# A change to a kernel

A Trainium2 kernel in Tile for eight cores. Each change is traced through the code before it is run; then its result is given, and at the end why.

## The inputs

From the reference program:

~~~python
kernel_name = 'mk_adaln_ffn_d2_seqx_r4_a8d453'
~~~

The reference program's inputs, by name, type and shape, before any split over the cores:

~~~text
x: bfloat16 [16, 256, 256]
cond_1024: bfloat16 [16, 256]
L0_cond_router_W: bfloat16 [512, 8]
L0_cond_router_bias: bfloat16 [8]
L0_cond_w1: bfloat16 [256, 512]
L0_cond_w3: bfloat16 [256, 512]
L0_cond_w2: bfloat16 [512, 256]
L0_cond_W1e: bfloat16 [8, 256, 256]
L0_cond_W2e: bfloat16 [8, 256, 256]
L0_ffn_gamma: bfloat16 [256]
L0_ffn_beta: bfloat16 [256]
L0_ffn_w_q: bfloat16 [2048, 256]
L0_ffn_keys: bfloat16 [8, 64, 2, 128]
L0_ffn_key_in: bfloat16 [4096, 256]
L0_ffn_key_out: bfloat16 [4096, 256]
L1_cond_Wx: bfloat16 [256, 1024]
L1_cond_Wh: bfloat16 [256, 1024]
L1_cond_b: bfloat16 [1024]
L1_ffn_ln1_g: bfloat16 [256]
L1_ffn_ln1_b: bfloat16 [256]
L1_ffn_w_qkv: bfloat16 [256, 768]
L1_ffn_b_qkv: bfloat16 [768]
L1_ffn_w_o: bfloat16 [256, 256]
L1_ffn_b_o: bfloat16 [256]
L1_ffn_ln2_g: bfloat16 [256]
L1_ffn_ln2_b: bfloat16 [256]
L1_ffn_gate_w: bfloat16 [256, 8]
L1_ffn_gate_b: bfloat16 [8]
L1_ffn_W1: bfloat16 [8, 256, 1024]
L1_ffn_b1: bfloat16 [8, 1024]
L1_ffn_W2: bfloat16 [8, 1024, 256]
L1_ffn_b2: bfloat16 [8, 256]
~~~

## The kernel

This version passes the check below. Parts that the changes do not touch are left out, as marked.

~~~python
import concourse.bass as bass
import concourse.tile as tile
from concourse import mybir
from concourse.masks import make_identity
A = mybir.ActivationFunctionType
O = mybir.AluOpType
dt = mybir.dt
AX = mybir.AxisListType
F32, F16, BF = dt.float32, dt.float16, dt.bfloat16
RSQRT2 = 0.7071067811865476
def input_shard_spec():
    ax = ("core_a", "core_b", "hbm")
    return {"x": (ax, None, None), "cond_1024": (ax, None)}
def kernel(tc, ins, outs, dbg=None):
    nc = tc.nc
    out = outs[0]
    P = 128
    mm = nc.tensor.matmul
    V, S, G = nc.vector, nc.scalar, nc.gpsimd
    from contextlib import ExitStack
    es = ExitStack()
    with es:
        cp = es.enter_context(tc.sbuf_pool(name="const", bufs=1))
# ... lines 24 to 44 left out
        def load(name, src, shape, eng=None, pat=None, reg=None, **kw):
# ... lines 46 to 77 left out
        wh = load("wh", "L1_cond_Wh", [P, 2, 1024], pat="(k p) n -> p k n", p=P)
# ... lines 79 to 95 left out
        V.tensor_copy(out=idh[:], in_=idb[:])
# ... lines 97 to 102 left out
        V.tensor_copy(out=iota8[:], in_=io[:, 0:8])
        iota1 = cp.tile([P, 64], F16, name="iota1")
        V.tensor_copy(out=iota1[:], in_=io[:])
# ... lines 106 to 108 left out
        V.tensor_copy(out=selb[:], in_=idh[0:8, 0:8].unsqueeze(2).broadcast_to([8, 8, P]))
# ... lines 110 to 119 left out
        V.tensor_copy(out=cnd[:], in_=cps0[:].rearrange("p (s k) -> p k s", s=2))
        condB = cp.tile([P, 2, P], BF, name="condB")
        V.tensor_copy(out=condB[:].rearrange("p k (s t) -> p k s t", s=2),
                      in_=cnd[:].unsqueeze(3).broadcast_to([P, 2, 2, 64]))
# ... lines 124 to 151 left out
        V.tensor_tensor(out=rsel[:], in0=rs[:], in1=rbias[:].unsqueeze(1).broadcast_to([P, 4, 8]), op=O.add)
# ... lines 153 to 156 left out
        V.tensor_tensor(out=msk[:], in0=rsel[:], in1=rmx[:, :, 1:2].broadcast_to([P, 4, 8]), op=O.is_ge)
        rg = w1p.tile([P, 4, 8], F32, name="rg")
        V.tensor_tensor(out=rg[:], in0=rs[:], in1=msk[:], op=O.mult)
        den = w1p.tile([P, 4], F32, name="den")
        V.tensor_reduce(out=den[:], in_=rg[:], op=O.add, axis=AX.X)
        flag = w1p.tile([P, 4], F32, name="flag")
        V.tensor_scalar(out=flag[:], in0=den[:], scalar1=1e-9, scalar2=None, op0=O.is_gt)
        rcp = w1p.tile([P, 4], F32, name="rcp")
        V.tensor_scalar(out=rcp[:], in0=den[:], scalar1=1e-9, scalar2=None, op0=O.add)
        V.reciprocal(out=rcp[:], in_=rcp[:])
        V.tensor_tensor(out=rcp[:], in0=rcp[:], in1=flag[:], op=O.mult)
        V.tensor_scalar(out=flag[:], in0=flag[:], scalar1=-0.5, scalar2=0.5, op0=O.mult, op1=O.add)
        V.tensor_tensor(out=rg[:], in0=rg[:], in1=rcp[:].unsqueeze(2).broadcast_to([P, 4, 8]), op=O.mult)
        V.tensor_tensor(out=msk[:], in0=msk[:], in1=flag[:].unsqueeze(2).broadcast_to([P, 4, 8]), op=O.mult)
        comb = w1p.tile([P, 4, 8], F16, name="comb")
        V.tensor_tensor(out=comb[:], in0=rg[:], in1=msk[:], op=O.add)
        vecT = cp.tile([P, 80], F32, name="vecT")
# ... lines 174 to 202 left out
        V.tensor_copy(out=vecT[:], in_=vps[:])
# ... lines 204 to 224 left out
        def m_part(q):
            for kt in range(2):
                mp = big("mp", [P, 8, 64])
                for h in range(8):
                    mm(mp[:, h, :], lhsT=wq[:, q * 8 + h, 128 * kt:128 * kt + 128],
                       rhs=kyT[:, h, :].rearrange("p (k q) -> p q k", q=2)[:, q, :], start=True, stop=True)
                S.activation(M[:, kt, 512 * q:512 * q + 512], mp[:].rearrange("p a b -> p (a b)"), A.Copy)
        xc = cp.tile([P, 2, 512], F16, name="xc")
# ... lines 233 to 236 left out
        V.tensor_scalar(out=gam3[:], in0=vecT[:, 4:6], scalar1=1.0 / 3.0, scalar2=None, op0=O.mult)
        for m in range(2):
            y = big("yc")
            for k in range(4):
                mm(y[:], lhsT=w2[:, k, 128 * m:128 * m + 128], rhs=hsh[:, k, :], start=(k == 0), stop=False)
            for k in range(16):
                mm(y[:], lhsT=w2e[:, k, 128 * m:128 * m + 128], rhs=hex_[:, k, :], start=False, stop=(k == 15))
            V.bn_stats(out=st[:, m, :], in_=y[:])
            V.bn_aggr(out=mv[:, m, :], in_=st[:, m, :])
            S.activation(xcf[:, m, :], y[:], A.Copy)
            S.activation(xc[:, m, :], y[:], A.Copy, scale=1.0 / 3.0)
# ... lines 248 to 251 left out
        V.tensor_copy(out=mvs[:], in_=mv[:].rearrange("p a b -> p (a b)"))
# ... lines 253 to 259 left out
        def t1mm(c, g, n):
            gp = big("gp", [P, n, P])
            for j in range(n):
                l = n * g + j
                for k in range(2):
                    mm(gp[:, j, :], lhsT=kinT[:, k, 128 * l:128 * l + 128], rhs=xc[:, k, 128 * c:128 * c + 128], start=(k == 0), stop=(k == 1))
            return gp
        def t1tile(c, g0, g1):
            for g in range(g0, g1):
                S.activation(t1all[:, 4 * g:4 * g + 4, 128 * c:128 * c + 128], t1mm(c, g, 4)[:], A.Gelu)
        def t1_ops(ops, c):
            for g in range(16):
# ... lines 272 to 276 left out
                ops("PE", 430, f, [], [key])
                ops("ACT", 270, lambda K=K, er=er: S.activation(er[:], K["t"][:], A.Erf, scale=RSQRT2), [key], ["er%d" % (g % 2)])
                ops("DVE", 335, lambda K=K, er=er, g=g: V.scalar_tensor_tensor(out=t1all[:, 2 * g:2 * g + 2, 128 * c:128 * c + 128], in0=er[:], scalar=1.0, in1=K["t"][:], op0=O.add, op1=O.mult),
                    ["er%d" % (g % 2), key], ["t1%d.%d" % (c, g)])
        ms.__exit__(None, None, None)
        with tc.collective(replica_groups=[list(range(8))], shared_outs=[allmv[:]], sems=1) as cc:
            (recv,) = cc.sems
            cc.remote_dma_broadcast_einops(allmv[:], mvs[:], remote_sem=recv, repeat="R p f -> S p R f")
            cc.wait_inc(recv, 16, acquire=[allmv[:]])
        ms = tc.manual_schedule(engines={E_.PE, E_.Activation, E_.DVE, E_.Pool})
        ms.__enter__()
        mu = w1p.tile([P, 4], F32, name="mu")
        V.tensor_reduce(out=mu[:], in_=allmv[:].rearrange("p r f -> p f r"), op=O.add, axis=AX.X)
        dm = w1p.tile([P, 8, 4], F32, name="dm")
        V.scalar_tensor_tensor(out=dm[:], in0=allmv[:], scalar=8.0, in1=mu[:].unsqueeze(1).broadcast_to([P, 8, 4]), op0=O.mult, op1=O.subtract)
        V.tensor_tensor(out=dm[:], in0=dm[:], in1=dm[:], op=O.mult)
        vm = w1p.tile([P, 4], F32, name="vm")
        V.tensor_reduce(out=vm[:], in_=dm[:].rearrange("p r f -> p f r"), op=O.add, axis=AX.X)
        var = w1p.tile([P, 2], F32, name="var")
        V.scalar_tensor_tensor(out=var[:], in0=vm[:, 0:4:2], scalar=1.0 / 64.0, in1=mu[:, 1:4:2], op0=O.mult, op1=O.add)
        V.tensor_scalar(out=var[:], in0=var[:], scalar1=0.125 / 9.0, scalar2=1e-5, op0=O.mult, op1=O.add)
        bsc = w1p.tile([P, 2], F32, name="bsc")
        G.tensor_tensor(out=bsc[:], in0=var[:], in1=eps[:, 0:2], op=O.pow)
        V.tensor_tensor(out=bsc[:], in0=bsc[:], in1=gam3[:], op=O.mult)
        bof = w1p.tile([P, 2], F32, name="bof")
        V.tensor_tensor(out=bof[:], in0=mu[:, 0:4:2], in1=bsc[:], op=O.mult)
        V.scalar_tensor_tensor(out=bof[:], in0=bof[:], scalar=-0.125, in1=vecT[:, 6:8], op0=O.mult, op1=O.add)
        def xnpart(c0, c1, e_):
            for m in range(2):
                e_.tensor_scalar(out=xn[:, m, c0:c1], in0=xcf[:, m, c0:c1], scalar1=bsc[:, m:m + 1], scalar2=bof[:, m:m + 1], op0=O.mult, op1=O.add)
# ... lines 307 to 309 left out
        x1T = cp.tile([P, 2, 512], F16, name="x1T")
        xW = cp.tile([P, 4, 8, P], F16, name="xW")
        gm = [0, 1, 2, 3, 4, 5, 6, 7]
        assert R1[0] <= 65536 - 4608 - 512 and R2[0] <= mark and R2b[0] <= mark + 32768, (R1, R2, mark, R2b)
# ... lines 314 to 318 left out
        class Ops:
            def __init__(self):
                self.l = []
            def __call__(self, eng, cost, fn, r=(), w=(), nb=-1):
                self.l.append([eng, cost, fn, tuple(r), tuple(w), nb])
            def run(self, a=0, b=None):
                for o_ in self.l[a:b]:
                    o_[2]()
        nhead = {}
        def peer_ops(c, parts):
            ops = Ops()
# ... lines 330 to 349 left out
            for q in range(2):
                for k in range(2):
                    def f(q=q, k=k):
                        if k == 0:
                            alloc("sp.%d" % q)
                        mm(K["sp.%d" % q][:], lhsT=xn[:, k, cs], rhs=M[:, k, 512 * q:512 * q + 512], start=(k == 0), stop=(k == 1))
                    ops("PE", 430, f, [], [u + "ps.sp%d" % q])
            for q in range(2):
                for h in range(8):
                    ops("DVE", 133, lambda q=q, h=h: V.max(out=sv[:, q, h, :], in_=K["sp.%d" % q][:, 64 * h:64 * h + 64]),
                        [u + "ps.sp%d" % q], ["sv%d%d" % (q, h)])
                for h in range(8):
                    ops("DVE", 137, lambda q=q, h=h: V.max_index(out=si[:, q, h, :], in_max=sv[:, q, h, :], in_values=K["sp.%d" % q][:, 64 * h:64 * h + 64]),
                        [u + "ps.sp%d" % q, "sv%d%d" % (q, h)], ["si%d%d" % (q, h)])
            for g in range(4):
                hs = slice(2 * g, 2 * g + 2)
                ops("DVE", 202, lambda hs=hs: V.tensor_tensor(out=gr[:, hs], in0=sv[:, 0, hs].unsqueeze(3).broadcast_to([P, 2, 8, 8]),
                                                              in1=sv[:, 1, hs].unsqueeze(2).broadcast_to([P, 2, 8, 8]), op=O.add),
                    ["sv%d%d" % (q, h) for q in range(2) for h in range(2 * g, 2 * g + 2)], ["gr%d" % g])
            for h in range(8):
                ops("DVE", 133, lambda h=h: V.max(out=tv[:, h, :], in_=grf[:, h, :]), ["gr%d" % (h // 2)], ["tv%d" % h])
            for h in range(8):
                ops("DVE", 137, lambda h=h: V.max_index(out=ti[:, h, :], in_max=tv[:, h, :], in_values=grf[:, h, :]),
                    ["gr%d" % (h // 2), "tv%d" % h], ["ti%d" % h])
# ... lines 374 to 376 left out
            ops("DVE", 140, lambda: V.tensor_tensor(out=td[:], in0=tv[:], in1=tv[:, :, 0:1].broadcast_to([P, 8, 8]), op=O.subtract), tvs, ["td"])
            ops("DVE", 100, lambda: V.tensor_scalar(out=ab[:, 0, :], in0=tif, scalar1=3, scalar2=None, op0=O.logical_shift_right), tis, ["ab0"])
            ops("DVE", 100, lambda: V.tensor_scalar(out=ab[:, 1, :], in0=tif, scalar1=7, scalar2=None, op0=O.bitwise_and), tis, ["ab1"])
            ops("ACT", 150, lambda: S.activation(e0[:], td[:], A.Tanh, scale=0.5), ["td"], ["e0"])
            nhead["th"] = len(ops.l)
            ops("DVE", 190, lambda: V.tensor_copy(out=sif[:], in_=si[:]), ["si%d%d" % (q, h) for q in range(2) for h in range(8)], ["sif"])
            for q in range(2):
                for g in range(4):
                    ops("DVE", 202, lambda q=q, g=g: V.tensor_tensor(
                        out=oh[:, q, 2 * g:2 * g + 2].rearrange("p h j a -> p (h j) a"),
                        in0=ab[:, q, 16 * g:16 * g + 16].unsqueeze(2).broadcast_to([P, 16, 8]),
                        in1=iota8[:].unsqueeze(1).broadcast_to([P, 16, 8]), op=O.is_equal), ["ab%d" % q], ["oh%d%d" % (q, g)])
            for q in range(2):
                for g in range(4):
                    ops("Pool", 330, lambda q=q, g=g: G.tensor_tensor(
                        out=oh[:, q, 2 * g:2 * g + 2], in0=oh[:, q, 2 * g:2 * g + 2],
                        in1=sif[:, q, 2 * g:2 * g + 2].unsqueeze(2).broadcast_to([P, 2, 8, 8]), op=O.mult),
                        ["sif", "oh%d%d" % (q, g)], ["oh%d%d" % (q, g)])
            ops("DVE", 105, lambda: V.tensor_scalar(out=e1[:], in0=e0[:], scalar1=-1.0, scalar2=1.0, op0=O.mult, op1=O.add), ["e0"], ["e1"])
            for g in range(2):
                ops("DVE", 270, lambda g=g: V.reciprocal(out=e1[:, 4 * g:4 * g + 4], in_=e1[:, 4 * g:4 * g + 4]), ["e1"], ["e1r%d" % g])
            ops("DVE", 135, lambda: V.scalar_tensor_tensor(out=e0[:], in0=e0[:], scalar=1.0, in1=e1[:], op0=O.add, op1=O.mult), ["e0", "e1", "e1r0", "e1r1"], ["e0"])
            ops("DVE", 130, lambda: V.tensor_reduce(out=zz[:], in_=e0[:], op=O.add, axis=AX.X), ["e0"], ["zz"])
            ops("DVE", 125, lambda: V.reciprocal(out=zz[:], in_=zz[:]), ["zz"], ["zz"])
            ops("DVE", 135, lambda: V.scalar_tensor_tensor(out=pk[:, 2, :].rearrange("p (h j) -> p h j", h=8), in0=e0[:], scalar=1.0 if c < 2 else 0.5,
                                                           in1=zz[:].unsqueeze(2).broadcast_to([P, 8, 8]), op0=O.mult, op1=O.mult), ["e0", "zz"], ["pk2"])
# ... lines 403 to 407 left out
                    ops("DVE", 202, lambda q=q, g=g: red(q, g), ["oh%d%d" % (q, g)], ["pk%d%d" % (q, g)])
            nhead["pp"] = len(ops.l)
            for s in range(2):
                ss = slice(64 * s, 64 * s + 64)
                def f(s=s, ss=ss):
                    alloc("pp.%d" % s, [P, 3, 64])
                    for j in range(3):
                        mm(K["pp.%d" % s][ss, j, :], lhsT=pk[ss, j, :], rhs=idh[ss, ss], start=True, stop=True)
                ops("PE", 320, f, ["pk%d%d" % (q, g) for q in range(2) for g in range(4)] + ["pk2"], [u + "ps.pp%d" % s])
                ops("DVE", 260, lambda s=s, ss=ss: V.tensor_copy(out=pT[ss], in_=K["pp.%d" % s][ss]), [u + "ps.pp%d" % s], ["pT%d" % s])
            out_ops = [ops]
            for pi, (a, b) in enumerate(parts):
                ops = Ops()
                out_ops.append(ops)
# ... lines 422 to 429 left out
        def peer_part(ops, c, pi, a, b, pT, K):
# ... lines 431 to 436 left out
            for q in range(a // 16, b // 16):
                qs = slice(16 * q, 16 * q + 16)
                for r in range(4):
                    rs_ = slice(16 * r, 16 * r + 16)
                    yk = "Y%d.%d" % (q, r)
                    ops("DVE", 202, lambda qs=qs, rs_=rs_: V.tensor_tensor(out=Y[:, rs_, qs], in0=iota3[:, rs_, qs], in1=pT[:, 1, qs].unsqueeze(1).broadcast_to([P, 16, 16]),
                                                                           op=O.is_equal), ["pT0", "pT1"], [yk])
                    we, wn, wc = (G, "Pool", 620) if r % 2 and c else (V, "DVE", 202)
                    ops(wn, wc, lambda qs=qs, rs_=rs_, we=we: we.tensor_tensor(out=Y[:, rs_, qs], in0=Y[:, rs_, qs], in1=pT[:, 2, qs].unsqueeze(1).broadcast_to([P, 16, 16]),
                                                                               op=O.mult), ["pT0", "pT1", yk], [yk])
                for g2 in range(8 * q, 8 * q + 8):
                    g2s = slice(2 * g2, 2 * g2 + 2)
                    ops("DVE", 202, lambda g2s=g2s: V.tensor_tensor(out=X[:, g2s], in0=iota1[:].unsqueeze(1).broadcast_to([P, 2, 64]),
                                                                    in1=pT[:, 0, g2s].unsqueeze(2).broadcast_to([P, 2, 64]), op=O.is_equal),
                        ["pT0", "pT1"], ["X%d" % g2])
            for g in range(a // 16, b // 16):
                for s in range(2):
                    ss = slice(64 * s, 64 * s + 64)
                    key = "wp.%d%d" % (s, g)
                    for q in range(4):
                        def f(s=s, g=g, q=q, ss=ss, key=key):
                            if q == 0:
                                alloc(key, [P, 16, 32])
                            for t in range(4 * q, 4 * q + 4):
                                tt = 16 * g + t
                                for hf in range(2):
                                    mm(K[u + key][64 * hf:64 * hf + 64, t, :], lhsT=X[ss, tt, :], rhs=Y[ss, 32 * hf:32 * hf + 32, tt],
                                       start=True, stop=True, skip_group_check=True)
                        tq = 4 * g + q
                        ops("PE", 220, f, ["X%d" % (2 * tq), "X%d" % (2 * tq + 1), *["Y%d.%d" % (g, r) for r in range(4)]], [u + "ps." + key])
                    for q in range(2):
                        ops("ACT", 270, lambda s=s, g=g, q=q, key=key: S.activation(
                            Wd[:, :, 64 * s + 16 * g + 8 * q:64 * s + 16 * g + 8 * q + 8].rearrange("p l t -> p t l"), K[u + key][:, 8 * q:8 * q + 8], A.Copy),
# ... lines 470 to 472 left out
            for g in range(32 // nl):
                gl = slice(nl * g, nl * g + nl)
                for s in range(2):
                    ops("DVE", 135, lambda gl=gl, s=s: V.tensor_tensor(out=Hv[:, gl, s, ts], in0=t1v[:, gl, c, s, ts], in1=Wv[:, gl, s, ts], op=O.mult),
                        wds + (["t1%d.%d" % (c, g2) for g2 in range(nl * g // 2, (nl * g + nl + 1) // 2)] if c > 1 else []), ["H%d.%s.%d" % (l, q, s) for l in range(nl * g, nl * g + nl) for q in blk])
            for m in range(2):
                for g in range(32 // nl):
                    def f(m=m, g=g):
                        if m == 0 and g == 0:
                            alloc("up.0", [P, 2, 2, n])
                        for l in range(nl * g, nl * g + nl):
                            mm(K[u + "up.0"][:, m], lhsT=kout[:, l, 128 * m:128 * m + 128], rhs=Hv[:, l, :, ts], start=(l == 0), stop=(l == 31))
                    ops("PE", 215, f, ["H%d.%s.%d" % (l, q, s) for l in range(nl * g, nl * g + nl) for q in blk for s in range(2)], [u + "ps.up"])
            for m in range(2):
                ops("DVE", 80 + 2 * n, lambda m=m: V.tensor_tensor(out=x1v[:, m, c, :, ts], in0=K[u + "up.0"][:, m], in1=xTv[:, m, c, :, ts], op=O.add),
                    [u + "ps.up"], ["x1T%d%d.%d" % (c, m, pi)])
            for hf in range(2):
                key = "xp.%d" % hf
                def f(hf=hf, key=key):
                    alloc(key, [P, 4, 2, n])
                    mm(K[u + key][:].rearrange("p j s t -> p j (s t)"), lhsT=lb[:, hf], rhs=idb[0:4, 0:4].unsqueeze(2).broadcast_to([4, 4, 2 * n]), start=True, stop=False, skip_group_check=True)
                ops("PE", 7 * n + 110, f, ["x1T%d0.%d" % (c, pi), "x1T%d1.%d" % (c, pi)], [u + "ps." + key])
                for j in range(4):
                    def f(hf=hf, j=j, key=key):
                        m = gm[4 * hf + j]
                        for k in range(2):
                            mm(K[u + key][:, j], lhsT=wx[:, k, 128 * m:128 * m + 128], rhs=x1v[:, k, c, :, ts], start=False, stop=(k == 1 and j == 3), skip_group_check=True)
                    ops("PE", (54 if n < 64 else 107) * 2 + 4, f, ["x1T%d0.%d" % (c, pi), "x1T%d1.%d" % (c, pi)], [u + "ps." + key])
                for q in range(2):
                    ops("ACT", 60 + 4 * n, lambda hf=hf, q=q, key=key: S.activation(xWv[:, c, 4 * hf + 2 * q:4 * hf + 2 * q + 2, :, ts].rearrange("p m s t -> p (m s) t"),
# ... lines 503 to 518 stand in the diff
                    i = self.n
                    self.n += 1
                    self.eng[i] = eng
                    deps = set()
                    for k in r:
                        if k in self.lastw:
                            deps.add(self.lastw[k])
                        self.readers.setdefault(k, []).append(i)
                    for k in w:
                        if k in self.lastw:
                            deps.add(self.lastw[k])
                        deps.update(self.readers.get(k, ()))
                        self.lastw[k] = i
                        self.readers[k] = []
                    deps.discard(i)
                    ps = [k for k in (*r, *w) if "ps." in k]
                    for k in ps:
                        self.users[k] = self.users.get(k, 0) + 1
                    self.q.append((i, eng, cost, fn, deps, nb, ps, self.grp, deadline))
            def ready(self, d, eng):
                if d not in self.done:
                    return 1e18
                return self.done[d] + (self.SAME if self.eng[d] == eng else self.LAT)[self.eng[d]]
            def run_free(self, hooks):
                free = dict(PE=0.0, ACT=0.0, DVE=0.0, Pool=0.0)
                keyof = {i: k for k, i in self.lastw.items()}
                while self.q:
                    best, seen, first = None, set(), self.q[0][7]
                    for idx, (i, eng, cost, fn, deps, nb, ps, grp, dl) in enumerate(self.q[:700]):
                        if any(d not in self.done for d in deps):
                            continue
                        st = max([free[eng]] + [self.ready(d, eng) for d in deps])
                        if best is not None and st >= best[0]:
                            continue
                        if any(k not in self.free_at for k in ps):
                            lim = self.maxps - (0 if grp == first else 1)
                            held = sorted(v for v in self.free_at.values() if v > st)
                            if len(held) >= lim:
                                if held[len(held) - lim] >= 1e17:
                                    continue
                                st = held[len(held) - lim]
                                if best is not None and st >= best[0]:
                                    continue
                        best = (st, idx)
                    st, idx = best
                    i, eng, cost, fn, deps, nb, ps, grp, dl = self.q.pop(idx)
                    fn()
                    free[eng] = self.done[i] = st + cost
                    for k in ps:
                        self.users[k] -= 1
# ... lines 569 to 574 stand in the diff
                cur, end = base + a, base + b
                if eng == "Pool":
                    cur = max(cur, self.pool_t)
                moved = True
                while moved and self.q:
                    moved = False
                    first = max(self.q[0][7], 2)
                    for idx, (i, e, cost, fn, deps, nb, ps, grp, dl) in enumerate(self.q[:400]):
                        if e != eng or nb > t or cur + cost > end and not (eng == "Pool" and cur < end):
                            continue
                        st = max([cur] + [self.ready(d, eng) for d in deps])
                        if st > cur + 130 or st + cost > end and eng != "Pool":
                            continue
                        new = [k for k in ps if k not in self.free_at]
                        if new:
                            live = sum(1 for v in self.free_at.values() if v > cur)
                            if live >= self.maxps - (0 if grp == first else 1):
                                continue
                        fn()
                        cur = st + cost
                        self.done[i] = cur
                        for k in ps:
                            self.users[k] -= 1
                            self.free_at[k] = 1e18 if self.users[k] else self.done[i] + self.LAT[eng]
                        del self.q[idx]
                        moved = True
                        break
                if eng == "Pool":
# ... lines 603 to 644 stand in the diff
            it.fill(t, "A1")
            it.fill(t, "G1")
            it.fill(t + 1, "D1") if t < 255 else None
        RK = [kin_off + 2048]
        kT = at(RK, [P, 4, 512], F16, "kT")
        qT = at(RK, [P, 4, 512], F16, "qT")
        nTa = at(RK, [P, 2, 512], F16, "nTa")
        vp = at(RK, [P, 4, 16, 17], F16, "vp")
        assert RK[0] <= kin_off + 16384
        wkq = cp.tile([P, 2, 2, 16, 32], F16, name="wkq")
        wv = cp.tile([P, 2, 256], F16, name="wv")
        bpad = cp.tile([1, 2, 16, 32], F16, name="bpad")
        bvr = cp.tile([1, 256], F16, name="bvr")
        biasT = cp.tile([P, 8], F32, name="biasT")
        mxp = cp.tile([P, 4, 4, 16], F32, name="mxp")
        mxk = cp.tile([P, 4, 16], F32, name="mxk")
        Ex = [cp.tile([P, 16, 32], F16, name="Ex%d" % i) for i in range(2)]
        l1b = cp.tile([P, 2], BF, name="l1b")
        V.tensor_copy(out=l1b[:], in_=vecT[:, 10:12])
        onesh = cp.tile([1, P], F16, name="onesh")
# ... lines 665 to 668 left out
        def l1init_ops(ops):
            K = {}
            t1k = ["t1%d.%d" % (c, g) for c in (2, 3) for g in range(16)]
            ops("Pool", 300, lambda: G.memset(vp[:, :, :, 16:17], 1.0), t1k, ["vp0"], nb=65)
            for i in range(2):
                ops("Pool", 600, lambda i=i: G.memset(Ex[i][:], 0.0), [], ["Ex%d" % i], nb=65)
            ops("Pool", 1740, lambda: G.memset(wkq[:], 0.0), [], ["wkq"], nb=40)
            ops("Pool", 200, lambda: G.memset(bpad[:], 0.0), [], ["bpad"], nb=40)
            ops("Pool", 100, lambda: G.memset(bpad[:, 1, :, 16:17], 1.0), ["bpad"], ["bpad1"])
            for k in range(2):
                g_ = vecT[:, 8 + k:9 + k]
                hd = lambda a: a.rearrange("p (h d) -> p h d", h=16)
                ops("Pool", 800, lambda k=k, g_=g_: G.tensor_scalar(out=wkq[:, k, 0, :, 0:16], in0=hd(wqkv[:, k, 0:256]), scalar1=g_, scalar2=0.25, op0=O.mult, op1=O.mult), ["wkq"], ["wq%d" % k])
                ops("Pool", 800, lambda k=k, g_=g_: G.tensor_scalar(out=wkq[:, k, 1, :, 0:16], in0=hd(wqkv[:, k, 256:512]), scalar1=g_, scalar2=None, op0=O.mult), ["wkq"], ["wk%d" % k])
                ops("Pool", 800, lambda k=k, g_=g_: G.tensor_scalar(out=wv[:, k, :], in0=wqkv[:, k, 512:768], scalar1=g_, scalar2=None, op0=O.mult), [], ["wv%d" % k], nb=40)
            for j in range(3):
                js = slice(256 * j, 256 * j + 256)
                def f(j=j, js=js):
                    K[j] = big("bp", [1, 256])
                    for k in range(2):
                        mm(K[j][:], lhsT=l1b[:, k:k + 1], rhs=wqkv[:, k, js], start=(k == 0), stop=(k == 1))
                ops("PE", 430, f, [], ["ps.bp%d" % j], nb=44)
                if j < 2:
                    ops("DVE", 335, lambda j=j, js=js: V.tensor_tensor(out=bpad[:, j, :, 0:16], in0=K[j][:].rearrange("p (h d) -> p h d", h=16),
                                                                       in1=bqkv[:, js].rearrange("p (h d) -> p h d", h=16), op=O.add), ["ps.bp%d" % j, "bpad", "bpad1"], ["brow%d" % j])
                else:
                    ops("DVE", 335, lambda j=j, js=js: V.tensor_tensor(out=bvr[:], in0=K[j][:], in1=bqkv[:, js], op=O.add), ["ps.bp%d" % j], ["brow2"])
            ops("Pool", 700, lambda: G.tensor_scalar(out=bpad[:, 0], in0=bpad[:, 0], scalar1=0.25, scalar2=None, op0=O.mult), ["brow0"], ["brow0"])
            def f():
                K["b"] = big("bT", [P, 8])
                for j in range(2):
                    for b in range(4):
                        mm(K["b"][:, 4 * j + b:4 * j + b + 1], lhsT=bpad[:, j, 4 * b:4 * b + 4, :].rearrange("p h d -> p (h d)"), rhs=onesh[:, 0:1], start=True, stop=True)
            ops("PE", 300, f, ["brow0", "brow1"], ["ps.bT"])
            ops("DVE", 90, lambda: V.tensor_copy(out=biasT[:], in_=K["b"][:]), ["ps.bT"], ["biasT"])
        def ln_stats(ops, u, src, pskey, sfx):
# ... lines 705 to 711 left out
            ops("Pool", 340, lambda: G.tensor_tensor(out=rr[:], in0=ve[:], in1=eps[:, 0:1], op=O.pow), ["ve" + sfx], ["rr" + sfx])
            return mv2, rr
        def l1pre_ops(ops, c):
            nb = 64 * c + 65
# ... lines 716 to 718 left out
            for s in range(2):
                def f(s=s):
                    if s == 0:
                        K["h"] = big("hps", [P, 2, P])
                    for k in range(2):
                        mm(K["h"][64 * s:64 * s + 64, k, :], lhsT=HT[:, 1 + 64 * c:65 + 64 * c, k, s], rhs=idh[:], start=True, stop=True, skip_group_check=True)
                ops("PE", 240, f, [], [u + "ps.h"], nb=nb)
            hp_ = lambda: K["h"][:].rearrange("p k t -> p (k t)")
            mv2, rr = ln_stats(ops, u, hp_, u + "ps.h", "")
            ops("DVE", 455, lambda: V.tensor_scalar(out=n[:], in0=hp_(), scalar1=mv2[:, 0:1], scalar2=rr[:], op0=O.subtract, op1=O.mult),
# ... lines 729 to 733 left out
            ops("PE", 215, f2, ["ln"], [u + "ps.n"])
            ops("ACT", 270, lambda: S.activation(nTv[:, :, :, c], K["n"][:].rearrange("p k (s t) -> p k s t", s=2), A.Copy), [u + "ps.n", "vp0"], ["nT%d" % c])
            for j, nm, dst in ((1, "k", kTv), (0, "q", qTv)):
                for hb in range(2):
                    def f3(j=j, nm=nm, hb=hb):
                        if hb == 0:
                            K[nm] = big("l" + nm, [P, 4, 2, 64])
                        for b in range(2 * hb, 2 * hb + 2):
                            for k in range(2):
                                mm(K[nm][:, b], lhsT=wkq[:, k, j, 4 * b:4 * b + 4, :].rearrange("p h d -> p (h d)"), rhs=nTv[:, k, :, c], start=(k == 0), stop=(k == 1))
                    ops("PE", 430, f3, ["nT%d" % c, "wq0", "wq1", "wk0", "wk1"], [u + "ps." + nm])
                for b in range(4):
                    ops("ACT", 251, lambda j=j, nm=nm, b=b, dst=dst: S.activation(dst[:, b, :, c], K[nm][:, b], A.Identity, bias=biasT[:, 4 * j + b:4 * j + b + 1]),
                        [u + "ps." + nm, "biasT"], ["%sT%d_%d" % (nm, c, b)])
        def v_ops(ops, s, kp):
# ... lines 749 to 751 left out
            for k in range(2):
                def f(k=k):
                    if k == 0:
                        K["v"] = big("lv", [P, 256])
                    mm(K["v"][:], lhsT=nTa[:, k, cs], rhs=wv[:, k, :], start=(k == 0), stop=False)
                    if k == 1:
                        mm(K["v"][:], lhsT=onesh[:], rhs=bvr[:], start=False, stop=True)
                ops("PE", 215 if k == 0 else 540, f, ["nT%d" % (2 * kp), "nT%d" % (2 * kp + 1), "wv0", "wv1", "brow2"], [u + "ps.v"])
            ops("ACT", 270, lambda: S.activation(vp[:, 2 * s + kp, :, 0:16], K["v"][:].rearrange("p (h d) -> p h d", h=16), A.Copy), [u + "ps.v", "vp0"], ["v%d%d" % (s, kp)])
        def qk_keys(nm, c):
            return ["%sT%d_%d" % (nm, c, b) for b in range(4)]
        def maxblock_ops(ops, qc, kc, cost=215):
            for r in range(4):
# ... lines 765 to 767 left out
                for g in range(2):
                    def f(r=r, hs=hs, K=K, g=g):
                        if g == 0:
                            K["t"] = big("sp2", [P, 4, 64])
                        for b in range(2 * g, 2 * g + 2):
                            for s in range(2):
                                mm(K["t"][64 * s:64 * s + 64, b, :], lhsT=qTv[hs, b, s, qc, :], rhs=kTv[hs, b, s, kc, :], start=True, stop=True,
                                   skip_group_check=True, tile_position=(32 * r, 64 * s))
                    ops("PE", cost, f, qk_keys("q", qc) + qk_keys("k", kc), [key])
# ... lines 777 to 779 left out
        def maxlast_ops(ops):
            for r in range(4):
                hs = slice(32 * r, 32 * r + 32)
                for g in range(2):
                    K = {}
                    key = "ps.ml%d%d" % (r, g)
                    def f(hs=hs, K=K, g=g, r=r):
                        K["t"] = big("sp2", [P, 2, 256])
                        for b in range(2):
                            for s in range(2):
                                mm(K["t"][64 * s:64 * s + 64, b, :], lhsT=qTv[hs, 2 * g + b, s, 3, :], rhs=kT[hs, 2 * g + b, 256 * s:256 * s + 256], start=True, stop=True,
                                   skip_group_check=True, tile_position=(32 * r, 64 * s))
                    ops("PE", 430, f, qk_keys("q", 3) + [k for c in range(4) for k in qk_keys("k", c)], [key])
                    ops("DVE", 610, lambda r=r, K=K, g=g: V.tensor_reduce(out=mxk[:, 3, r + 8 * g:r + 8 * g + 5:4], in_=K["t"][:], op=O.max, axis=AX.X), [key], ["mxk3.%d%d" % (r, g)])
        def maxfinish_ops(ops, qc):
# ... lines 795 to 800 left out
            ops("DVE", 80, lambda: V.tensor_scalar(out=e[:, :, 16], in0=mxk[:, qc, :], scalar1=-1.0, scalar2=None, op0=O.mult),
                ["mxk%d" % qc] + ["mxk3.%d%d" % (r, g) for r in range(4) for g in range(2)] * (qc == 3), [ek])
            def f():
                K["t"] = big("qm", [P, 4, 2, 64])
                for b in range(4):
                    mm(K["t"][:, b], lhsT=idh[:], rhs=qTv[:, b, :, qc], start=True, stop=False)
                    mm(K["t"][:, b].rearrange("p s t -> p (s t)"), lhsT=e[:, 4 * b:4 * b + 4, :].rearrange("p h d -> p (h d)"), rhs=idh[:], start=False, stop=True)
            ops("PE", 600, f, [ek] + qk_keys("q", qc), ["ps.qm%d" % qc])
            for g in range(2):
                ops("ACT", 270, lambda g=g: S.activation(qTv[:, 2 * g:2 * g + 2, :, qc], K["t"][:, 2 * g:2 * g + 2], A.Copy), ["ps.qm%d" % qc], qk_keys("q", qc)[2 * g:2 * g + 2] + ["qm%d.%d" % (qc, g)])
        xnpart0()
        HALF = [(0, 32), (32, 64)]
        PARTS = [(0, 16), (16, 32), (32, 64)]
        o0 = peer_ops(0, PARTS)
        nsp = 4
        nth = nhead["th"]
        o0[0].run(0, nsp)
        t1tile(0, 0, 8)
        o0[0].run(nsp, nth)
        t1tile(1, 0, 4)
        npp = nhead["pp"]
# ... lines 822 to 828 stand in the diff
        p_ = Ops()
        p_.l, o0[2].l = pre, [o for o in o0[2].l if o not in pre]
        o0[1].run(0, nh)
        p_.run(0, 10)
        o0[1].run(nh, na)
        p_.run(10, 16)
        o0[1].run(na)
        p_.run(16)
        it = Inter()
        o1 = peer_ops(1, HALF)
# ... lines 839 to 850 stand in the diff
            it.add(hd, 64 * c)
# ... lines 852 to 860 stand in the diff
            for j in range(c + 1):
                maxblock_ops(o_, c, j)
            for j in range(c):
                maxblock_ops(o_, j, c)
            if c == 1:
                for s in range(2):
                    v_ops(o_, s, 0)
            it.add(o_, 256)
        RM2 = [mark]
# ... lines 870 to 875 stand in the diff
                mw1 = load(name="mw1", src="L1_ffn_W1", reg=RM, shape=[P, 16, 1024], pat="e (k p) n -> p (e k) n", p=P)
            if t == 192:
                mw2 = load(name="mw2", src="L1_ffn_W2", reg=RM2, shape=[P, 64, 256], pat="e (k p) n -> p (e k) n", p=P)
            lstm_step(t, it)
        for o in it.q:
            o[3]()
        RT = [0]
        h2T = at(RT, [P, 2, 512], F16, "h2T")
        xa = at(RT, [P, 4, 256], F32, "xa")
        hids = [at(RT, [P, 8, 256], F16, "hid%d" % i) for i in range(2)]
        Pt = [at(RT, [P, 2, 2, 4, 512], F16, "Pt0"), at([65536 + 16384], [P, 2, 2, 4, 512], F16, "Pt1")]
        assert RT[0] <= 32768 and 65536 + 32768 <= kin_off + 2048
        every = at([65536], [P, 2, 8, 512], BF, "every")
        ew = w1p.tile([P, 4, 8], F32, name="ew")
        ewT = w1p.tile([8, 512], F16, name="ewT")
        ob = [w1p.tile([P, 512], BF, name="ob%d" % i) for i in range(2)]
        def attend_ops(ops, qh):
            for s in range(2):
                for kp in range(2):
                    for r in range(4):
# ... lines 896 to 898 left out
                        def f(K=K, s=s, kp=kp, r=r, hs=hs):
                            K["t"] = big("sp3", [P, 4, P])
                            for b in range(4):
                                mm(K["t"][:, b, :], lhsT=kT[hs, b, 256 * s + 128 * kp:256 * s + 128 * kp + 128],
                                   rhs=qT[hs, b, 256 * s + 128 * qh:256 * s + 128 * qh + 128], start=True, stop=True, skip_group_check=True, tile_position=(32 * r, 0))
                        ops("PE", 260, f, ["qm%d.%d" % (c, g) for c in (2 * qh, 2 * qh + 1) for g in range(2)] + [k for c in range(4) for k in qk_keys("k", c)], [key])
                        ops("ACT", 478, lambda K=K, s=s, kp=kp, r=r: S.activation(Pt[qh][:, s, kp, r, :], K["t"][:].rearrange("p a b -> p (a b)"), A.Exp), [key], ["P%d%d%d%d" % (qh, s, kp, r)])
                tile_ops(ops, qh, s)
        def tile_ops(ops, qh, s):
# ... lines 908 to 918 left out
            for g in range(4):
                def f(g=g):
                    if g == 0:
                        K["o"] = big("op", [P, 16, 17])
                    for h in range(4 * g, 4 * g + 4):
                        for kp in range(2):
                            mm(K["o"][:, h, :], lhsT=Pt[qh][:, s, kp, h % 4, 128 * (h // 4):128 * (h // 4) + 128], rhs=vp[:, 2 * s + kp, h, :],
                               start=(kp == 0), stop=(kp == 1), skip_group_check=True)
                ops("PE", 220, f, ["P%s%d%d" % (x, kp, r) for kp in range(2) for r in range(4)] + ["v%d%d" % (s, kp) for kp in range(2)], ["ps.o" + x])
            ops("DVE", 150, lambda: V.reciprocal(out=rz, in_=K["o"][:, :, 16]), ["ps.o" + x], ["sm" + z])
            ops("DVE", 335, lambda: V.tensor_tensor(out=on[:], in0=K["o"][:, :, 0:16], in1=rz.unsqueeze(2).broadcast_to([P, 16, 16]), op=O.mult), ["ps.o" + x, "sm" + z], ["on" + z])
# ... lines 930 to 933 left out
            ops("PE", 130, f, ["on" + z], ["ps.ot" + x])
            ops("DVE", 150, lambda: V.tensor_copy(out=onT[:], in_=K["ot"][:]), ["ps.ot" + x], ["onT" + z])
            def f():
                K["a"] = big("attn", [P, 256])
                mm(K["a"][:], lhsT=onesb[:], rhs=bo[:], start=True, stop=False, skip_group_check=True)
                for k in range(2):
                    mm(K["a"][:, 128 * k:128 * k + 128], lhsT=HT[:, 1 + 128 * qh:129 + 128 * qh, k, s], rhs=idh[:], start=False, stop=False, skip_group_check=True)
                for k in range(2):
                    mm(K["a"][:], lhsT=onT[:, k, :], rhs=wo[:, k, :], start=False, stop=(k == 1), skip_group_check=True)
            ops("PE", 700, f, ["onT" + z], ["ps.a" + x])
            mv2, rr = ln_stats(ops, x, lambda: K["a"][:], "ps.a" + x, "t" + z)
            ops("DVE", 455, lambda: V.tensor_scalar(out=n2[:], in0=K["a"][:], scalar1=mv2[:, 0:1], scalar2=rr[:], op0=O.subtract, op1=O.mult),
                ["ps.a" + x, "mv2t" + z, "rrt" + z], ["n2" + z])
            ops("ACT", 270, lambda: S.activation(xa[:, i, :], K["a"][:], A.Copy), ["ps.a" + x], ["xa%d" % i])
# ... lines 948 to 951 left out
            ops("PE", 130, f, ["n2" + z], ["ps.n" + x])
            for k in range(2):
                ops("DVE", 252, lambda k=k: V.tensor_scalar(out=h2T[:, k, hc_], in0=K["n"][:, k, :], scalar1=vecT[:, 12 + k:13 + k], scalar2=vecT[:, 14 + k:15 + k],
                                                            op0=O.mult, op1=O.add), ["ps.n" + x], ["h2%d.%d" % (i, k)])
            def f():
                K["g"] = big("lg", [P, 8])
                for k in range(2):
                    mm(K["g"][:], lhsT=h2T[:, k, hc_], rhs=gw[:, k, :], start=(k == 0), stop=False)
                mm(K["g"][:], lhsT=onesb[:], rhs=gb[:], start=False, stop=True)
            ops("PE", 80, f, ["h2%d.%d" % (i, k) for k in range(2)], ["ps.g" + x])
# ... lines 962 to 964 left out
            ops("ACT", 60, lambda: S.activation(gd, gd, A.Exp), ["gd" + z], ["gd" + z])
            ops("DVE", 75, lambda: V.tensor_tensor(out=gk, in0=gk, in1=gd, op=O.mult), ["gk" + z, "gd" + z], ["gk" + z])
            ops("DVE", 75, lambda: V.tensor_reduce(out=gs, in_=gk, op=O.add, axis=AX.X), ["gk" + z], ["gs" + z])
            ops("DVE", 75, lambda: V.reciprocal(out=gs, in_=gs), ["gs" + z], ["gs" + z])
            ops("DVE", 75, lambda: V.tensor_scalar(out=ew[:, i, :], in0=gk, scalar1=gs, scalar2=None, op0=O.mult), ["gk" + z, "gs" + z], ["ew%d" % i])
# ... lines 970 to 973 left out
            ops("PE", 60, f, ["ewh" + z], ["ps.e" + x])
            ops("DVE", 130, lambda: V.tensor_copy(out=ewT[:, 128 * i:128 * i + 128], in_=K["e"][:]), ["ps.e" + x], ["ewT%d" % i])
            def f():
                K["b"] = big("bb", [P, 256])
                mm(K["b"][:], lhsT=ewT[:, 128 * i:128 * i + 128], rhs=b2[:], start=True, stop=False, skip_group_check=True)
                for k in range(2):
                    mm(K["b"][:, 128 * k:128 * k + 128], lhsT=x1T[:, k, 256 * s + 128 * qh:256 * s + 128 * qh + 128], rhs=idh[:], start=False, stop=True, skip_group_check=True)
            ops("PE", 270, f, ["ewT%d" % i], ["ps.b" + x])
            ops("DVE", 335, lambda: V.tensor_tensor(out=xa[:, i, :], in0=xa[:, i, :], in1=K["b"][:], op=O.add), ["ps.b" + x, "xa%d" % i], ["xa%d" % i])
        def moe_ops(ops, qh):
            cols = slice(256 * qh, 256 * qh + 256)
            def expert_in(e):
                hid, hk = hids[e % 2], "hid%d." % (e % 2)
                for f2 in range(4):
                    K = {}
                    key = "ps.h%d%d%d" % (qh, e, f2)
                    def f(K=K, f2=f2):
                        K["t"] = big("hp2", [P, 2, 256])
                        for j in range(2):
                            ff = 2 * f2 + j
                            for k in range(2):
                                mm(K["t"][:, j, :], lhsT=mw1[:, 2 * e + k, 128 * ff:128 * ff + 128], rhs=h2T[:, k, cols], start=(k == 0), stop=(k == 1))
                    ops("PE", 525, f, ["h2%d.%d" % (2 * qh + s, k) for s in range(2) for k in range(2)], [key])
                    for j in range(2):
                        ff = 2 * f2 + j
                        bcol = vecT[:, 16 + 8 * e + ff:17 + 8 * e + ff]
                        if j == 0 or f2 == 3:
                            ops("ACT", 358, lambda K=K, j=j, ff=ff, bcol=bcol: S.activation(hid[:, ff, :], K["t"][:, j, :], A.Relu, bias=bcol), [key], [hk + "%d" % ff])
# ... lines 1002 to 1004 left out
            def expert_out(e):
                hid, hk = hids[e % 2], "hid%d." % (e % 2)
                for s in range(2):
# ... lines 1008 to 1010 left out
                    for g in range(2):
                        def f(K=K, s=s, g=g):
                            if g == 0:
                                K["t"] = big("yo", [P, 256])
                            for ff in range(4 * g, 4 * g + 4):
                                mm(K["t"][:], lhsT=hid[:, ff, 128 * s:128 * s + 128], rhs=mw2[:, 8 * e + ff, :], start=(ff == 0), stop=(ff == 7))
                        ops("PE", 525, f, [hk + "%d" % ff for ff in range(4 * g, 4 * g + 4)], [key])
                    ops("DVE", 398, lambda K=K, i=i: V.scalar_tensor_tensor(out=xa[:, i, :], in0=K["t"][:], scalar=ew[:, i, e:e + 1], in1=xa[:, i, :], op0=O.mult, op1=O.add),
                        [key, "xa%d" % i, "ew%d" % i], ["xa%d" % i])
            expert_in(0)
            for e in range(8):
                if e < 7:
                    expert_in(e + 1)
                expert_out(e)
            for s in range(2):
                i = 2 * qh + s
                ops("DVE", 200, lambda i=i, s=s: V.tensor_copy(out=ob[qh][:, 256 * s:256 * s + 256], in_=xa[:, i, :]), ["xa%d" % i] + ["ob%d" % (i - 1)] * s, ["ob%d" % i])
        def send(qh):
            with tc.collective(replica_groups=[list(range(8))], shared_outs=[every[:, qh]], sems=1) as cc:
                (recv,) = cc.sems
                cc.remote_dma_broadcast_einops(every[:, qh], ob[qh][:], remote_sem=recv, repeat="R p f -> S p R f")
                cc.wait_inc(recv, 16, acquire=[every[:, qh]])
# ... lines 1033 to 1039 stand in the diff
        l1pre_ops(g0, 3)
        for j in range(2):
            maxblock_ops(g0, j, 3)
            maxfinish_ops(g0, j)
        for s in range(2):
            v_ops(g0, s, 1)
        attend_ops(g1, 0)
        maxblock_ops(g2, 2, 3)
        maxfinish_ops(g2, 2)
        maxlast_ops(g2)
        maxfinish_ops(g2, 3)
        attend_ops(g3, 1)
        moe_ops(g4, 0)
        for g_ in (g0, g1, g2, g3, g4):
            it.add(g_)
        g5 = Ops()
        moe_ops(g5, 1)
        it.add(g5)
        it.run_free({"ob1": lambda: send(0)})
        ms.__exit__(None, None, None)
        send(1)
~~~

## The check

Each version is built for the chip and then run in the instruction-level simulator with its race detector on. The run must end, and the outputs must be finite and agree with the reference within bounds. A version can fail by a data race, a semaphore race, a deadlock, NaN or inf, wrong values, a read of memory that it has not written, or a refusal by the build. The simulator fills memory that was never written with NaN and refuses most reads of bytes that still belong to an earlier tile. Tile gives a tile its slot at its first write; tiles of one tag take their slots in the order in which the code first writes them, while other ready work may be reordered; a deadlock over slots is found when the kernel is built.

## Change 1, to the kernel above

~~~diff
--- before.py
+++ after.py
@@ -503,16 +503,15 @@
                                                                             K[u + key][:, 2 * q:2 * q + 2].rearrange("p m s t -> p (m s) t"), A.Copy),
                         [u + "ps." + key], ["xW%d.%d.%d%d" % (c, pi, hf, q)])
         class Inter:
-            STEP = 1380.0
+            STEP = 1362.0
             LAT = dict(PE=230.0, ACT=220.0, DVE=210.0, Pool=260.0)
             SAME = dict(PE=0.0, ACT=150.0, DVE=125.0, Pool=150.0)
-            WIN = dict(D1=("DVE", -130, 480), D2=("DVE", 840, 1165), A2=("ACT", 556, 880), A1=("ACT", 1045, 1650), P0=("PE", 324, 550),
-                       P1=("PE", 700, 1235), G1=("Pool", 0, 1380))
+            WIN = dict(D1=("DVE", -130, 460), D2=("DVE", 880, 1145), A2=("ACT", 660, 930), A1=("ACT", 1010, 1635), P1=("PE", 432, 1200), G1=("Pool", 0, 1362))
             def __init__(self):
                 self.q, self.lastw, self.readers, self.done, self.free_at = [], {}, {}, {}, {}
                 self.users, self.n, self.grp, self.eng = {}, 0, 0, {}
                 self.pool_t = 0.0
-                self.maxps = 4
+                self.maxps = 3
             def add(self, ops, deadline=None):
                 self.grp += 1
                 for eng, cost, fn, r, w, nb in ops.l:
@@ -569,6 +568,16 @@
                         self.free_at[k] = 1e18 if self.users[k] else st + cost + self.LAT[eng]
                     if keyof.get(i) in hooks:
                         hooks[keyof[i]]()
+            def force(self, t):
+                for o in [o for o in self.q if o[8] is not None and o[8] <= t]:
+                    i, eng, cost, fn, deps, nb, ps, grp, dl = o
+                    assert all(d in self.done for d in deps) and all(k in self.free_at for k in ps), "late"
+                    fn()
+                    self.done[i] = t * self.STEP
+                    for k in ps:
+                        self.users[k] -= 1
+                        self.free_at[k] = 1e18 if self.users[k] else self.done[i] + self.LAT[eng]
+                    self.q.remove(o)
             def fill(self, t, win):
                 eng, a, b = self.WIN[win]
                 base = t * self.STEP
@@ -603,42 +612,42 @@
                     self.pool_t = cur
         HT = cp.tile([P, 257, 2, 2], F16, name="HT")
         DB = [cp.tile([P, 8], F32, name="DB%d" % i) for i in range(2)]
-        sF = [cp.tile([P, 4], F32, name="sF%d" % i) for i in range(2)]
+        CS = [cp.tile([P, 8], F32, name="CS%d" % i) for i in range(2)]
         sO = [cp.tile([P, 4], F32, name="sO%d" % i) for i in range(2)]
         LP = {}
         def lstm_init():
             V.tensor_copy(out=HT[:, 0], in_=cnd[:])
-            for n in ("pFO", "pI", "pG", "pC"):
+            for n in ("pF", "pI", "pG", "pO", "pC"):
                 LP[n] = big(n)
             V.memset(LP["pI"][:, 8:24], 0.0)
-            V.memset(LP["pC"][:, 0:16], 0.0)
+            V.memset(CS[1][:], 0.0)
         def lstm_step(t, it):
             c, tt = t // 64, t % 64
             b = t % 2
             xv = xW[:, c].rearrange("p m (s t) -> p m s t", s=2)[:, :, :, tt]
-            pFO, pI, pG, pC = [LP[n] for n in ("pFO", "pI", "pG", "pC")]
+            pF, pI, pG, pO, pC = [LP[n] for n in ("pF", "pI", "pG", "pO", "pC")]
             DA = pI[:, 8 + 8 * b:16 + 8 * b]
-            CC, CO, th = pC[:, 8 * b:8 * b + 8], pC[:, 8 - 8 * b:16 - 8 * b], pC[:, 16 + 4 * b:20 + 4 * b]
-            for ps, j0, n in ((pFO, 2, 4), (pG, 6, 2), (pI, 0, 2)):
+            CC, th, sF = pC[:, 8 * b:8 * b + 8], pC[:, 16 + 4 * b:20 + 4 * b], pC[:, 24 + 4 * b:28 + 4 * b]
+            for ps, j0, n in ((pF, 2, 2), (pG, 6, 2), (pI, 0, 2), (pO, 4, 2)):
                 mm(ps[:, 0:2 * n].rearrange("p (m s) -> p m s", s=2), lhsT=idh[:], rhs=xv[:, j0:j0 + n], start=True, stop=False, skip_group_check=True)
-            def gate(ps, j0, col):
+            def gate(ps, j0):
                 for j in range(2):
                     for k in range(2):
                         m = gm[j0 + j]
-                        mm(ps[:, col + 2 * j:col + 2 * j + 2], lhsT=wh[:, k, 128 * m:128 * m + 128], rhs=HT[:, t, k, :], start=False, stop=(k == 1 and j == 1), skip_group_check=True)
-            gate(pFO, 2, 0)
-            S.activation(sF[b][:], pFO[:, 0:4], A.Sigmoid)
-            V.tensor_tensor(out=DB[b][:, 1:8:2], in0=CO[:, 1:8:2], in1=sF[b][:], op=O.mult)
-            gate(pG, 6, 0)
+                        mm(ps[:, 2 * j:2 * j + 2], lhsT=wh[:, k, 128 * m:128 * m + 128], rhs=HT[:, t, k, :], start=False, stop=(k == 1 and j == 1), skip_group_check=True)
+            gate(pF, 2)
+            S.activation(sF, pF[:, 0:4], A.Sigmoid)
+            V.tensor_tensor(out=DB[b][:, 1:8:2], in0=CS[1 - b][:, 1:8:2], in1=sF, op=O.mult)
+            gate(pG, 6)
             S.activation(DB[b][:, 0:8:2], pG[:, 0:4], A.Tanh)
-            gate(pI, 0, 0)
+            gate(pI, 0)
             S.activation(DA[:, 1:8:2], pI[:, 0:4], A.Sigmoid)
-            it.fill(t, "P0")
-            gate(pFO, 4, 4)
+            gate(pO, 4)
+            S.activation(sO[b][:], pO[:, 0:4], A.Sigmoid)
             it.fill(t, "A2")
-            S.activation(sO[b][:], pFO[:, 4:8], A.Sigmoid)
             V.tensor_tensor_scan(out=CC, data0=DA, data1=DB[b][:], initial=0.0, op0=O.mult, op1=O.add)
             S.activation(th, CC[:, 1:8:2], A.Tanh)
+            V.tensor_tensor_scan(out=CS[b][:], data0=DA, data1=DB[b][:], initial=0.0, op0=O.mult, op1=O.add)
             it.fill(t, "D2")
             V.tensor_tensor(out=HT[:, t + 1].rearrange("p k s -> p (k s)"), in0=th, in1=sO[b][:], op=O.mult)
             it.fill(t, "P1")
@@ -822,7 +831,7 @@
         o0[0].run(nth, npp)
         o0[0].run(npp)
         t1tile(1, 4, 8)
-        S.activation(sF[0][:], vecT[:, 0:4], A.Sigmoid)
+        S.activation(sO[0][:], vecT[:, 0:4], A.Sigmoid)
         lstm_init()
         pre, nh = [o for o in o0[2].l if o[0] == "DVE"][:16], next(i for i, o in enumerate(o0[1].l) if o[4][0].startswith("H"))
         na = next(i for i, o in enumerate(o0[1].l) if o[4][0].startswith("x1T"))
@@ -839,12 +848,16 @@
         sims = Ops()
         sims.l, o1[0].l = o1[0].l[:nsp], o1[0].l[nsp:]
         it.add(o0[2], 16)
+        it.add(o0[3], 32)
         it.add(sims, 64)
-        it.add(o0[3], 32)
         it.add(o1[0], 64)
         it.add(o1[1], 64)
         it.add(o1[2], 96)
         for c in range(2, 4):
+            if c == 3:
+                o_ = Ops()
+                l1init_ops(o_)
+                it.add(o_, 182)
             o_ = Ops()
             t1_ops(o_, c)
             hd, p0_, p1_ = peer_ops(c, HALF)
@@ -852,9 +865,6 @@
             it.add(o_, 64 * c)
             it.add(p0_, 64 * c)
             it.add(p1_, 64 * c + 32)
-        o_ = Ops()
-        l1init_ops(o_)
-        it.add(o_, 182)
         for c in range(3):
             o_ = Ops()
             l1pre_ops(o_, c)
@@ -870,6 +880,7 @@
         for t in range(256):
             late=[(o[7],o[1],o[2],o[0]) for o in it.q if o[8] is not None and o[8]<=t]
             print("LATE",t,len(late),len(it.q)) if late or t%32==0 else None
+            it.force(t)
             if t == 182:
                 assert all(it.lastw[k] in it.done for k in ("wq0", "wq1", "wk0", "wk1", "wv0", "wv1", "brow0", "brow1", "brow2"))
                 RM = [32768]
@@ -1033,7 +1044,7 @@
             for r in range(8):
                 (nc.scalar if qh and r % 2 else nc.sync).dma_start(out=out[2 * r:2 * r + 2, 128 * qh:128 * qh + 128, :].rearrange("s t d -> t s d"),
                                                                    in_=every[:, qh, r].rearrange("p (s d) -> p s d", s=2))
-        S.activation(sF[0][:], sF[0][:], A.Exp, scale=0.0)
+        S.activation(sO[0][:], sO[0][:], A.Exp, scale=0.0)
         it = Inter()
         it.maxps = 8
         g0, g1, g2, g3, g4 = [Ops() for _ in range(5)]
~~~

### Trace

1. The diff, hunk by hunk.
- `Inter`: STEP 1380 becomes 1362, the windows move, `P0` is dropped, and `maxps` goes from 4 to 3.
- `force(t)` is new. It runs overdue ops and asserts that their dependencies are done and their PSUM keys are open.
- LSTM: SBUF tiles `CS` replace `sF`. `pFO` splits into `pF` and `pO`. `sF` becomes columns 24:32 of `pC`. A second scan writes `CS[b]`.
- Table warm-up: `sF[0]` becomes `sO[0]`.
- Queue order: `o0[3]` goes ahead of `sims`. `l1init_ops` moves from after the `c` loop to the head of the `c == 3` trip.
- `it.force(t)` is called at each step. The final Exp dummy uses `sO[0]`.

2. PSUM count. Before, four LSTM banks plus `maxps` 4 made 8. Now `for n in ("pF", "pI", "pG", "pO", "pC")` makes five, plus 3, which is 8 again. The bank count closes.

3. Does every LSTM column have a writer before its first read? At t=0, b=0, the f product reads `CS[1][:, 1:8:2]`, zeroed by `V.memset(CS[1][:], 0.0)`. `sF` is `pC[:, 24:28]`, written by the Sigmoid just before. DA is `pI[:, 8:16]`: its even columns come from the memset of 8:24 and its odd ones from the Sigmoid. CC is `pC[:, 0:8]`, all eight columns written by the first scan before the Tanh reads 1:8:2. The dropped memset of `pC[:, 0:16]` only served the old `CO` read, which is gone. At t=1, b=1, the product reads `CS[0]`, written by the second scan at t=0. At t=255 it reads `CS[0]` from t=254. This closes.

4. Are the scan values right? An even column gives 0*state + g = g. An odd one gives i*g + f*c. The second scan has the same inputs, so the odd columns of `CS[b]` hold c. Correct.

5. Operand rules. The Trainium skill's PSUM page allows a VectorE instruction one tensor input from PSUM. The f product has CS in SBUF and sF in PSUM. Both scans have DA in PSUM and DB in SBUF. The output product has th in PSUM and sO in SBUF. All PSUM writes are fp32. Legal.

6. Bank sharing and accumulation bits. ACT writes sF into the `pC` bank, which DVE read for th one step earlier. The old code also put th from ACT and CC from DVE into that bank, and Tile orders accesses that share a bank. No matmul writes `pC`. In `pI`, `start=True` clears bits and not data, so the zeros in columns 8:24 stay. `pF` and `pO` each hold one group of four columns. This closes.

7. Names. `gate(ps, j0)` has four calls, all with two arguments. `P0` has neither a window nor a printed call left. Both printed dummy activations were renamed. The tiles' data in SBUF grow by 32 bytes per partition.

8. `force`. An overdue op whose PSUM key was never opened trips `assert ... "late"`. Whether any op is overdue depends on the whole packing, including left-out op lists, so it cannot be totalled here. The chance remains that this assertion stops the build.

9. The move of `l1init_ops`. Its first op is `G.memset(vp[:, :, :, 16:17], 1.0)` with reads `t1k`, the keys `t1%d.%d` for c in (2, 3). How does `add` treat a key that no queued op has written yet? The line is `if k in self.lastw: deps.add(self.lastw[k])`, so an unknown key adds nothing. Before, `l1init_ops` was added after both `t1_ops(o_, 2)` and `t1_ops(o_, 3)`, so all 32 keys were known. Now it is added at the start of the c=3 trip, so the 16 keys `t13.*` are absent and only `t12.*` binds. The later `t1_ops` adds take `readers` of each `t13.g` as a dependency, because `deps.update(self.readers.get(k, ()))` applies to written keys.

10. Step 9 needs completing: what does that reader edge do? The memset is registered as a reader of `t13.g`. When `t1_ops(3)` adds its DVE op writing `t13.g`, that op gets the memset as a dependency. The edge is therefore reversed: each c=3 t1 result must be issued after the vp memset. The memset is forced before the DVE half, while the PE op of a group carries only its own PSUM key.

11. Can all 16 c=3 PE ops still run before the memset? Each opens a PSUM key that its DVE op must release, and that DVE op waits for the memset. At most `maxps` = 3 keys are live in `fill`, so at most three groups can be multiplied first. At least 13 of the 16 c=3 groups therefore multiply after the memset, on any packing.

12. Does `vp` share bytes with what those matmuls read? They read `kinT[:, k, 128 * l:...]` for l up to 31, 2 x 4096 two-byte elements = 16384 bytes. The new region starts at `RK = [kin_off + 2048]`. kT takes 4096 bytes to +6144, qT to +10240, nTa 2048 to +12288, vp 4*16*17*2 = 2176 to +14464. The guard is `assert RK[0] <= kin_off + 16384`, exactly the size of kinT. The placement of kinT is in a left-out line, but the name `kin_off`, that size, and the wait of vp on the t1 keys agree. vp then covers kinT elements 6144 to 7231: k=1, columns 2048 to 3135, blocks l = 16 to 24. Every 17th element there is overwritten.

13. Do those blocks get read after the memset? `t1_ops` emits two blocks per group, so l = 16 to 24 belong to groups 8 to 12. With groups taken in queue order, at most groups 0 to 2 precede the memset, so groups 8 to 12 follow it. The c=3 matmuls read kinT with about one weight in 17 of that half overwritten.

14. The rest of the chain. nTa writes wait on `vp0`, which used to carry the t1 wait for kT, qT and nTa too. `l1pre_ops` for c=0 has nb = 65, so nT, kT and qT writes could also precede c=3 t1 work and destroy more of kinT. The memset alone is enough.

15. What form does the failure take? Tile orders accesses to the same bytes in the order they are issued, so a memset issued before the matmul is waited for. That is an ordered overwrite and not a race. The values are finite. The `at(...)` body is left out. If it made separate tiles, a refused read or a slot cycle would be possible, but hand-set byte offsets look like views of one region, where no ownership check applies.

16. Weighing. The LSTM rewrite holds up: its riskiest read, `CS[1 - b]`, is closed by the memset and the second scan. The moved `l1init_ops` loses the wait on the c=3 t1 keys and even reverses it, on every packing. Every token of the last quarter gets wrong t1 activations for several key blocks. The forecast is finite wrong values, with a smaller chance of a build stop or a refused read.

Verdict before the run: it gives wrong values (chance of passing: 8 in 100).

### Result

The version deadlocked.

~~~text
concourse.bass_interp.DeadlockException: Deadlock detected!
Tile mw1_9023 (needed by I-9024, InstDMACopy from kernel.py::51) is waiting for a slot of tag 'offset=32768 bytes=32768 bufs=1 align_bytes=32' of pool 'arena' (bufs=1); live tiles on the bytes of that tag's free slots: bqkv_154, wqkv_152.
Tile mw2_9486 (needed by I-9487, InstDMACopy from kernel.py::51) is waiting for a slot of tag 'offset=112640 bytes=32768 bufs=1 align_bytes=32' of pool 'arena' (bufs=1); live tiles on the bytes of that tag's free slots: Hd_633, Wd_632, X_630, Y_631.
Tile vp_644 (needed by I-5594, InstMemset from kernel.py::681) is waiting for a slot of tag 'offset=108544 bytes=2176 bufs=1 align_bytes=32' of pool 'arena' (bufs=1); live tiles on the bytes of that tag's free slots: kinT_421.
If tiles on the same bytes must be live at the same time, give one of them other bytes, for example with offset= or a larger ring window.
Core 0, ins I-5653, InstTensorTensor from kernel.py::445 deadlocked waiting for instruction I-5594, InstMemset from kernel.py::681 to start in instruction I-5653
Core 0, ins I-5812, InstMatmult from kernel.py::463 deadlocked waiting for instruction I-5653, InstTensorTensor from kernel.py::445 to complete in instruction I-5812
Core 0, ins I-5813, InstMatmult from kernel.py::463 deadlocked waiting for instruction I-5812, InstMatmult from kernel.py::463 to start in instruction I-5813
Core 0, ins I-5814, InstMatmult from kernel.py::463 deadlocked waiting for instruction I-5653, InstTensorTensor from kernel.py::445 to complete in instruction I-5814
Core 0, ins I-5814, InstMatmult from kernel.py::463 deadlocked waiting for instruction I-5812, InstMatmult from kernel.py::463 to start in instruction I-5814
Core 0, ins I-5816, InstMatmult from kernel.py::463 deadlocked waiting for instruction I-5653, InstTensorTen
~~~

## Trying a fix

Steps 9 to 12 found it: `vp_644` overlaps `kinT_421`, whose c=3 readers follow the memset. The slot request makes it a cycle: Pool holds I-5653 behind I-5594, and PE holds I-5812 and likely later `kinT` matmuls behind I-5653. The memset needs queueing after every t1 key. Message cut.

~~~diff
--- before.py
+++ after.py
@@ -678,6 +678,4 @@
         def l1init_ops(ops):
             K = {}
-            t1k = ["t1%d.%d" % (c, g) for c in (2, 3) for g in range(16)]
-            ops("Pool", 300, lambda: G.memset(vp[:, :, :, 16:17], 1.0), t1k, ["vp0"], nb=65)
             for i in range(2):
                 ops("Pool", 600, lambda i=i: G.memset(Ex[i][:], 0.0), [], ["Ex%d" % i], nb=65)
@@ -732,5 +730,5 @@
                     for k in range(2):
                         mm(K["h"][64 * s:64 * s + 64, k, :], lhsT=HT[:, 1 + 64 * c:65 + 64 * c, k, s], rhs=idh[:], start=True, stop=True, skip_group_check=True)
-                ops("PE", 240, f, [], [u + "ps.h"], nb=nb)
+                ops("PE", 240, f, ["vp0"], [u + "ps.h"], nb=nb)
             hp_ = lambda: K["h"][:].rearrange("p k t -> p (k t)")
             mv2, rr = ln_stats(ops, u, hp_, u + "ps.h", "")
@@ -866,4 +864,8 @@
             it.add(p0_, 64 * c)
             it.add(p1_, 64 * c + 32)
+        t1k = ["t1%d.%d" % (c, g) for c in (2, 3) for g in range(16)]
+        o_ = Ops()
+        o_("Pool", 300, lambda: G.memset(vp[:, :, :, 16:17], 1.0), t1k, ["vp0"], nb=65)
+        it.add(o_, 192)
         for c in range(3):
             o_ = Ops()
~~~

All 32 t1 keys are known when the memset is added, so every printed `kinT` reader is issued first. The rest of `l1init_ops` stays early with deadline 182; the memset gets 192, like the c=3 t1 ops. Reading `vp0` at `ps.h` keeps `l1pre_ops` from holding one of three PSUM places while waiting for it. The packing changes, so `force` may still assert "late", or a fault hidden so far may appear. The dependency itself is closed. Chance of passing: 76 in 100.

The patched version passed the check.

The run confirms that with all 32 t1 keys bound the slot cycle is gone; it was not run on a chip. The patch cures the fault for the check and keeps the rest of `l1init_ops` early. Its `vp0` read at `ps.h` adds more order than the fault needs: `nT` already waits for `vp0`. It puts the l1pre heads of c=0 and c=1 behind all the c=3 t1 work. The head of c=2 has nb = 193, past the memset's deadline of 192, so it came after that work anyway. No run tested that hunk alone. That the PE ops of `t1_ops` read `kinT` through `t1mm` rests on left-out lines 272 to 276.

## Why change 1 failed

`add` binds a read only to a key already in `lastw`, so a block queued before its writers loses the wait. Tile gives a tile its slot at its first write, and that write waits for the last use of the earlier tile on the same bytes. A fixed order of the engines, as under `tc.manual_schedule` here, that holds that last use behind the write closes a cycle. Before the change, `l1init_ops` was added after both `t1_ops` calls, so the t1 keys protected these lines.

On a chip. The build stops while the instructions are being ordered, so no program exists and nothing reaches a chip.

The trace in hindsight. Steps 9 to 12 found the lost wait, the reversed edge and the overlap with kinT. Step 15 went wrong: "hand-set byte offsets look like views of one region, where no ownership check applies". The body of `at(...)` is left out, but `kT = at(RK, [P, 4, 512], F16, "kT")` passes a shape, a dtype and a name per buffer, as a tile call does, and the check guards bytes that belong to an earlier tile. With separate tiles, step 13's own finding gives a wait for a reader that is issued later. The ordered overwrite of steps 12, 13, 15 and 16 does not happen, nor does the further one of step 14.

Step 8's "late" assertion stopped neither the failing version nor the patched version, in which `force` is unchanged.

To carry over. When a change queues a block earlier in a scheduler that skips keys not yet in `lastw`, list the keys its ops read that only later `add` calls write. If such an op is the first write of a tile on another tile's bytes, check that the old tile's last reader is issued before it, since otherwise the wait for the slot can close a cycle.
